# A change to a kernel

A Trainium2 kernel in raw Bass. Each change is traced through the code before it is run; then its result is given, and at the end why.

## The inputs

From the reference program:

~~~python
kernel_name = 'mk_conv_seq_d1_conv_nchw128_1a1f66'
_drawn_inputs = setup_inputs
def setup_inputs(seed: int = 0):
    np.random.seed(seed)
    _w = jnp.asarray
    def _rec_inputs():
        import jax
        import jax.numpy as jnp
        _gk = jax.random.key(seed)
        x = -0.0003957 + 1 * jax.random.normal(jax.random.fold_in(_gk, 1), (32, 128, 56, 56), jnp.float32)
        return x
    x = _rec_inputs()
    def _L0_conv_setup():
        import jax, jax.numpy as jnp
        import numpy as np
        POOL_K = 8
        THRESH = 0.05
        EPS = 1e-05
        def _round_ste(x):
            return x + jax.lax.stop_gradient(jnp.round(x) - x)
        def _quant_act_uint(x, scale, bits):
            n = 2.0 ** bits - 1.0
            return jnp.clip(_round_ste(x / scale), 0.0, n) * scale
        def _quant_weight_per_oc(w, bits):
            n = 2.0 ** (bits - 1) - 1.0
            s = jnp.max(jnp.abs(w), axis=(1, 2, 3), keepdims=True) / n
            return jnp.clip(_round_ste(w / s), -n, n) * s
        def _conv(x, w):
            return jax.lax.conv_general_dilated(x, w, window_strides=(1, 1), padding=((1, 1), (1, 1)), dimension_numbers=('NCHW', 'OIHW', 'NCHW'))
        def _predictor_mask(x):
            B, C, H, W = x.shape
            pooled = x.reshape(B, C, H // POOL_K, POOL_K, W // POOL_K, POOL_K).mean(axis=(3, 5))
            m = pooled >= THRESH
            m = jnp.repeat(jnp.repeat(m, POOL_K, axis=2), POOL_K, axis=3)
            return jax.lax.stop_gradient(m)
        key = jax.random.key(seed)
        k1, k2, k3 = jax.random.split(key, 3)
        x = jax.random.normal(k1, (32, 128, 56, 56), jnp.float32)
        w_high = jax.random.normal(k2, (128, 128, 3, 3), jnp.float32) * 0.05
        w_low = jax.random.normal(k3, (128, 128, 3, 3), jnp.float32) * 0.05
        return {'x': x, 'w_high': w_high, 'w_low': w_low, 'act_scale_high': jnp.float32(0.02), 'act_scale_low': jnp.float32(0.04)}
    _L0_conv_all = _L0_conv_setup()
    _L0_conv_in = {k: v for k, v in _L0_conv_all.items() if k in ('w_high', 'w_low', 'act_scale_high', 'act_scale_low', )}
    del _L0_conv_all
    return {
        "x": x,
        "L0_conv_w_high": _L0_conv_in["w_high"],
        "L0_conv_w_low": _L0_conv_in["w_low"],
        "L0_conv_act_scale_high": _L0_conv_in["act_scale_high"],
        "L0_conv_act_scale_low": _L0_conv_in["act_scale_low"],
    }
def setup_inputs(seed=0):
    import zlib
    import numpy as np
    out = dict(_drawn_inputs(seed))
    spreads = {}
    factors = {}
    for name, (base, spread) in spreads.items():
        noise = np.random.default_rng([zlib.crc32(name.encode()), seed]).standard_normal(out[name].shape)
        drawn = base * np.exp(spread * noise) if base else spread * noise
        out[name] = jnp.asarray(drawn.astype(out[name].dtype))
    for name, factor in factors.items():
        out[name] = (out[name] * factor).astype(out[name].dtype)
    return out
~~~

## The kernel

This version passes the check below.

~~~python
from contextlib import ExitStack
import concourse.bass as bass
from concourse import mybir
ALU = mybir.AluOpType
ACT = mybir.ActivationFunctionType
AX = mybir.AxisListType
F32 = mybir.dt.float32
F16 = mybir.dt.float16
I16 = mybir.dt.int16
U8 = mybir.dt.uint8
POOL = 8
THRESH = 0.05
EPS = 1e-5
TAPS = 9
BITS = {"h": (8, 8), "l": (4, 4)}
def conv_program(nc, x, w_high, w_low, scale_high, scale_low, y):
    B, C, H, W = x.shape
    OC = w_high.shape[0]
    P = 128
    assert C == P and OC == P and H == 56 and W % POOL == 0 and B % 2 == 0 and B >= 6
    BY, BX = H // POOL, W // POOL
    HW = H * W
    ROWS = POOL
    N = ROWS * W
    assert N <= 512
    PITCH = W + 2
    PLANE = (H + 2) * PITCH + 4
    PAIRS = 4
    BANDS = (("direct", 16), ("winograd", 0), ("direct", 40), ("winograd", 24), ("direct", 48))
    WINO = [row for kind, row in BANDS if kind == "winograd"]
    NW = len(WINO)
    WSTEP = (WINO[1] - WINO[0]) * PITCH
    UNITS = [(row, j) for kind, row in BANDS for j in ((None,) if kind == "direct" else range(4))]
    NU = len(UNITS)
    FIRST_STORE = 24
    FIRST_APPLY = 4
    POOL_PARTS = ((0, 1), (1, 2), (2, 3), (3, BY))
    HALVED = BY - 3
    EXTRA = 2 * 3
    MATS = TAPS + EXTRA
    BORDERS = 4 * 6
    xd = x.rearrange("b c h w -> b c (h w)")
    yd = y.rearrange("b c h w -> b c (h w)")
    with ExitStack() as ctx:
        def sb(name, shape, dt):
            return ctx.enter_context(nc.sbuf_tensor(name, shape, dt))
        def sem(name):
            return ctx.enter_context(nc.semaphore(name))
        psum = ctx.enter_context(nc.psum_tensor("psum", [P, 2 * PAIRS, 512], F32))
        xbuf = [sb(f"xbuf{p}", [P, HW], F32) for p in range(2)]
        ybuf = [sb(f"ybuf{p}", [P, HW], F32) for p in range(2)]
        rounded = {k: sb(f"rounded_{k}", [P, HW], t) for k, t in (("h", U8), ("l", I16))}
        clipped = {k: sb(f"clipped_{k}", [P, HW], F16) for k in "hl"}
        plane = {k: [sb(f"plane_{k}{p}", [P, PLANE], F16) for p in range(2)] for k in "hl"}
        v03 = {k: [sb(f"v03_{k}{p}", [P, NW, (2 * ROWS + 1) * PITCH + 4], F16) for p in range(2)] for k in "hl"}
        v1 = {k: [sb(f"v1_{k}{p}", [P, NW, ROWS * PITCH + 4], F16) for p in range(2)] for k in "hl"}
        v2 = {k: [sb(f"v2_{k}{p}", [P, NW, ROWS * PITCH + 4], F16) for p in range(2)] for k in "hl"}
        half_sum = sb("half_sum", [P, HALVED, POOL // 2 * W], F32)
        pooled = sb("pooled", [P, BY * BX], F32)
        chosen = {k: sb(f"chosen_{k}", [P, BY * BX], F16) for k in "hl"}
        mask = {k: sb(f"mask_{k}", [P, BY, W], F16) for k in "hl"}
        parts = [sb(f"parts{w}", [P, 4, N], F32) for w in range(NW)]
        sums = [sb(f"sums{w}", [P, 2, N], F32) for w in range(NW)]
        PART_AT = (0, 2, 3, 1)
        wraw = {k: sb(f"wraw_{k}", [P, C, TAPS], F32) for k in "hl"}
        wint = {k: sb(f"wint_{k}", [P, C, TAPS], I16) for k in "hl"}
        wq = {k: sb(f"wq_{k}", [P, MATS, C], F16) for k in "hl"}
        g02 = {k: sb(f"g02_{k}", [P, 3, C], F16) for k in "hl"}
        half_g1 = {k: sb(f"half_g1_{k}", [P, 3, C], F16) for k in "hl"}
        wT = {k: sb(f"wT_{k}", [P, MATS, OC], F16) for k in "hl"}
        ident = sb("ident", [P, P], F16)
        zero = sb("zero", [P, 1], F16)
        act_scale = {k: sb(f"act_scale_{k}", [P, 1], F32) for k in "hl"}
        inv_act = {k: sb(f"inv_act_{k}", [P, 1], F32) for k in "hl"}
        eps_int = {k: sb(f"eps_int_{k}", [P, 1], I16) for k in "hl"}
        q_eps = {k: sb(f"q_eps_{k}", [P, 1], F32) for k in "hl"}
        neg_q_eps = {k: sb(f"neg_q_eps_{k}", [P, 1], F32) for k in "hl"}
        w_max = {k: sb(f"w_max_{k}", [P, 1], F32) for k in "hl"}
        w_scale = {k: sb(f"w_scale_{k}", [P, 1], F32) for k in "hl"}
        w_inv = {k: sb(f"w_inv_{k}", [P, 1], F32) for k in "hl"}
        w_sum = {k: sb(f"w_sum_{k}", [P, 1], F32) for k in "hl"}
        out_scale = {k: sb(f"out_scale_{k}", [P, 1], F32) for k in "hl"}
        neg_out_scale = {k: sb(f"neg_out_scale_{k}", [P, 1], F32) for k in "hl"}
        bias_part = {k: sb(f"bias_part_{k}", [P, 1], F32) for k in "hl"}
        bias = sb("bias", [P, 1], F32)
        s_scales = sem("scales_loaded")
        s_w = {k: sem(f"w_loaded_{k}") for k in "hl"}
        s_ident = sem("ident_ready")
        s_chain = sem("setup_chain")
        s_act = sem("act_scales_ready")
        s_border = sem("borders_ready")
        s_out_scales = sem("out_scales_ready")
        s_wq = {k: sem(f"wq_ready_{k}") for k in "hl"}
        s_wt = {k: sem(f"w_transposed_{k}") for k in "hl"}
        s_wT = {k: sem(f"wT_ready_{k}") for k in "hl"}
        s_x = [sem(f"x_loaded{p}") for p in range(2)]
        s_half = sem("half_sums_ready")
        s_pooled = sem("x_pooled")
        s_chosen = sem("blocks_chosen")
        s_mask = sem("masks_ready")
        s_round = {k: sem(f"rounded_ready_{k}") for k in "hl"}
        s_clip = {k: sem(f"clipped_ready_{k}") for k in "hl"}
        s_plane = {k: sem(f"plane_ready_{k}") for k in "hl"}
        s_v = {k: sem(f"v_ready_{k}") for k in "hl"}
        s_high = sem("high_product")
        s_low = sem("low_product")
        s_part = sem("high_scaled")
        s_both = sem("both_scaled")
        s_sums = sem("sums_ready")
        s_merged = sem("band_merged")
        s_stored = [sem(f"y_stored{p}") for p in range(2)]
        block = ctx.enter_context(nc.Block())
        def rows(buf, at, count, step=1):
            return buf[:, at:at + count * step * PITCH].rearrange("p (h s w) -> p h s w", s=step, w=PITCH)[:, :, 0, 0:W]
        def moving(k, p, row, j, t):
            if j is None:
                return rows(plane[k][p], (row + t // 3) * PITCH + 1 + t % 3, ROWS)
            w = WINO.index(row)
            if j in (1, 2):
                return rows((v1, v2)[j - 1][k][p][:, w, :], 1 + t, ROWS)
            return rows(v03[k][p][:, w, :], (j // 3) * PITCH + 1 + t, ROWS, 2)
        def stationary(k, j, t):
            if j is None:
                return wT[k][:, t, :]
            return wT[k][:, {0: 0, 1: TAPS, 2: TAPS + 3, 3: 6}[j] + t, :]
        def first_image(n):
            return isinstance(n, int) and n == 0
        def early(n):
            return isinstance(n, int) and n < 2
        def loaded(i):
            return 16 * i + 16
        def over_images(eng, body):
            body(0, 0, 2)
            body(0, 1, 2)
            with eng.Fori(1, B // 2 - 1) as i:
                body(i, 0, 2)
                body(i, 1, 2)
            body(B // 2 - 1, 0, 1)
            body(B // 2 - 1, 1, 0)
        @block.sync
        def _(sp):
            for k, scale in (("h", scale_high), ("l", scale_low)):
                sp.dma_start(act_scale[k][:, :], scale.to_broadcast([P, 1])).then_inc(s_scales, 16)
            sp.dma_start(wraw["h"][:, :, :].rearrange("p c t -> p (c t)"),
                         w_high.rearrange("o c a b -> o (c a b)")).then_inc(s_w["h"], 16)
            sp.dma_start(xbuf[0][:, :], xd[0, :, :]).then_inc(s_x[0], 16)
            sp.dma_start(wraw["l"][:, :, :].rearrange("p c t -> p (c t)"),
                         w_low.rearrange("o c a b -> o (c a b)")).then_inc(s_w["l"], 16)
            sp.dma_start(xbuf[1][:, :], xd[1, :, :]).then_inc(s_x[1], 16)
            def load(i, p):
                n = 2 * (i - 1) + p
                sp.wait_ge(s_pooled, held(i, len(POOL_PARTS) * (n + 1)))
                sp.wait_ge(s_round["l"], held(i, 2 * n + 2))
                sp.wait_ge(s_round["h"], held(i, 2 * n + 2))
                sp.dma_start(xbuf[p][:, :], xd[bass.ds(2 * i + p, 1), :, :].rearrange("b c n -> (b c) n")
                             ).then_inc(s_x[p], 16)
            def held(i, value):
                return value if isinstance(i, int) else sp.snap(value)
            def step(i, p, ahead, last=False):
                n = 2 * i + p
                cut = FIRST_STORE * W
                all_units, all_bands = held(i, n * NU + NU), held(i, n * NW + NW)
                sp.wait_ge(s_merged, n * NW + 1)
                sp.dma_start(yd[bass.ds(n, 1), :, 0:cut].rearrange("b c n -> (b c) n"),
                             ybuf[p][:, 0:cut]).then_inc(s_stored[p], 16)
                if ahead:
                    load(i + 1 + p, 1 - p)
                sp.wait_ge(s_merged, all_bands)
                if not last:
                    sp.wait_ge(s_both, all_units)
                    sp.dma_start(yd[bass.ds(n, 1), :, cut:HW].rearrange("b c n -> (b c) n"),
                                 ybuf[p][:, cut:HW]).then_inc(s_stored[p], 16)
                else:
                    tail = BANDS[-1][1] * W
                    sp.dma_start(yd[n, :, cut:tail], ybuf[p][:, cut:tail]).then_inc(s_stored[p], 16)
                    sp.wait_ge(s_both, all_units)
                    sp.dma_start(yd[n, :, tail:HW], ybuf[p][:, tail:HW]).then_inc(s_stored[p], 16)
            load(1, 0)
            with sp.Fori(0, B // 2 - 2) as i:
                step(i, 0, True)
                step(i, 1, True)
            step(B // 2 - 2, 0, True)
            step(B // 2 - 2, 1, False)
            step(B // 2 - 1, 0, False)
            step(B // 2 - 1, 1, False, last=True)
            sp.wait_ge(s_stored[0], 32 * (B // 2))
            sp.wait_ge(s_stored[1], 32 * (B // 2) + 16)
        @block.gpsimd
        def _(pool):
            nc.gpsimd.memset(zero[:, :], 0.0).then_inc(s_ident, 1)
            nc.gpsimd.memset(ident[:, :], 0.0).then_inc(s_ident, 1)
            pool.wait_ge(s_ident, 2)
            nc.gpsimd.affine_select(out=ident[:, :], in_=ident[:, :], compare_op=ALU.not_equal, fill=1.0,
                                    base=0, pattern=[[-1, P]], channel_multiplier=1).then_inc(s_ident, 1)
            pool.wait_ge(s_act, 1)
            for k in "hl":
                for p in range(2):
                    top = plane[k][p][:, 0:PITCH + 2]
                    sides = plane[k][p][:, 2 * PITCH:(H + 1) * PITCH].rearrange("p (h w) -> p h w", w=PITCH)[:, :, 0:2]
                    bottom = plane[k][p][:, (H + 1) * PITCH:PLANE]
                    for part in (top, sides, bottom):
                        shape = list(part.shape)
                        src = zero[:, :].to_broadcast(shape) if len(shape) == 2 else \
                            zero[:, :].unsqueeze(2).to_broadcast(shape)
                        nc.gpsimd.tensor_scalar(part, src, neg_q_eps[k][:, 0:1], None, ALU.add
                                                ).then_inc(s_border, 1)
                    for buf, at in ((v03, 2 * ROWS * PITCH), (v2, ROWS * PITCH)):
                        nc.gpsimd.memset(buf[k][p][:, :, at:at + 2], 0.0).then_inc(s_border, 1)
                    closing = v1[k][p][:, :, ROWS * PITCH:ROWS * PITCH + 2]
                    nc.gpsimd.tensor_scalar(closing, zero[:, :].unsqueeze(2).to_broadcast(list(closing.shape)),
                                            neg_q_eps[k][:, 0:1], 2.0, ALU.add, ALU.mult).then_inc(s_border, 1)
            def half_sums(i, p):
                n = 2 * i + p
                pool.wait_ge(s_x[p], loaded(i))
                if not first_image(n):
                    pool.wait_ge(s_pooled, len(POOL_PARTS) * n)
                halves = xbuf[p][:, (BY - HALVED) * POOL * W:HW].rearrange("p (a y w) -> p a y w", a=HALVED, y=2)
                nc.gpsimd.tensor_tensor(half_sum[:, :, :], halves[:, :, 0, :], halves[:, :, 1, :], ALU.add
                                        ).then_inc(s_half, 1)
            def merge(n, p, w):
                last_unit = UNITS.index((WINO[w], 3))
                part = parts[w]
                pool.wait_ge(s_both, n * NU + last_unit + 1)
                if not first_image(n):
                    pool.wait_ge(s_merged, (n - 1) * NW + w + 1)
                for e, op in enumerate((ALU.add, ALU.subtract)):
                    nc.gpsimd.tensor_tensor(sums[w][:, e, :], part[:, PART_AT[1], :], part[:, PART_AT[2], :], op
                                            ).then_inc(s_sums, 1)
                pool.wait_ge(s_sums, 2 * (n * NW + w + 1))
                out = ybuf[p][:, WINO[w] * W:(WINO[w] + 2 * ROWS) * W]
                nc.gpsimd.tensor_tensor(out.rearrange("p (h e w) -> p e h w", e=2, w=W),
                                        part[:, 0:2, :].rearrange("p e (h w) -> p e h w", w=W),
                                        sums[w][:, :, :].rearrange("p e (h w) -> p e h w", w=W), ALU.add
                                        ).then_inc(s_merged, 1)
            half_sums(0, 0)
            half_sums(0, 1)
            def body(i, p, after):
                n = 2 * i + p
                if not early(n):
                    pool.wait_ge(s_stored[p], 32 * i)
                merge(n, p, 0)
                if after == 2:
                    half_sums(i + 1, p)
                merge(n, p, 1)
            over_images(pool, body)
        @block.tensor
        def _(pe):
            pe.wait_ge(s_ident, 3)
            for n, k in enumerate("hl"):
                pe.wait_ge(s_wq[k], 4)
                for t in range(MATS):
                    bank = psum[:, 2 * n + t // 8, :].bitcast(F16)
                    last = nc.tensor.transpose(bank[:, (t % 8) * OC:(t % 8 + 1) * OC], wq[k][:, t, :], ident[:, :])
                    if t == 7 or t == MATS - 1:
                        last.then_inc(s_wt[k], 1)
            for k in "hl":
                pe.wait_ge(s_wT[k], 2)
            pe.wait_ge(s_border, BORDERS)
            def body(i, p, _):
                n = 2 * i + p
                for u, (row, j) in enumerate(UNITS):
                    pair = u % PAIRS
                    back = PAIRS if u >= PAIRS else NU - max(c for c in range(NU) if c % PAIRS == pair) + u
                    if u >= PAIRS or not first_image(n):
                        pe.wait_ge(s_both, n * NU + u - back + 1)
                    for k, done in (("h", s_high), ("l", s_low)):
                        if u == 0:
                            pe.wait_ge(s_plane[k], 2 * n + 2)
                        if j == 0 and row == WINO[0]:
                            pe.wait_ge(s_v[k], 3 * n + 3)
                        count = TAPS if j is None else 3
                        for t in range(count):
                            last = nc.tensor.matmul(psum[:, 2 * pair + (k == "l"), 0:N], stationary(k, j, t),
                                                    moving(k, p, row, j, t), start=(t == 0), stop=(t == count - 1))
                        last.then_inc(done, 1)
            over_images(pe, body)
        @block.scalar
        def _(act):
            def cut(part):
                at = FIRST_APPLY * POOL * W
                return slice(0, at) if part == 0 else slice(at, HW)
            def quantise(k, i, p, part):
                n = 2 * i + p
                if part == 0:
                    act.wait_ge(s_x[p], loaded(i))
                    if not first_image(n):
                        act.wait_ge(s_clip[k], 2 * n)
                nc.scalar.activation(rounded[k][:, cut(part)], xbuf[p][:, cut(part)], ACT.Relu,
                                     scale=inv_act[k][:, 0:1]).then_inc(s_round[k], 1)
            def shift_high(n, part):
                act.wait_ge(s_round["h"], 2 * n + part + 1)
                if part == 0 and not first_image(n):
                    act.wait_ge(s_plane["h"], 2 * n)
                nc.scalar.activation(clipped["h"][:, cut(part)], rounded["h"][:, cut(part)], ACT.Identity,
                                     bias=neg_q_eps["h"][:, 0:1]).then_inc(s_clip["h"], 1)
            def masks(n):
                act.wait_ge(s_chosen, 2 * n + 2)
                for k in "hl":
                    if not first_image(n):
                        act.wait_ge(s_plane[k], 2 * n)
                    nc.scalar.copy(mask[k][:, :, :].rearrange("p a (b x) -> p (a b) x", x=POOL),
                                   chosen[k][:, :].unsqueeze(2).to_broadcast([P, BY * BX, POOL])
                                   ).then_inc(s_mask, 1)
            act.wait_ge(s_act, 1)
            for part in range(2):
                quantise("h", 0, 0, part)
            for part in range(2):
                shift_high(0, part)
            for part in range(2):
                quantise("l", 0, 0, part)
            masks(0)
            for part in range(2):
                quantise("l", 0, 1, part)
            for n, k in enumerate("hl"):
                for m, (t0, t1) in enumerate(((0, 8), (8, MATS))):
                    act.wait_ge(s_wt[k], m + 1)
                    bank = psum[:, 2 * n + m, :].bitcast(F16)
                    nc.scalar.copy(wT[k][:, t0:t1, :], bank[:, 0:(t1 - t0) * OC].rearrange("p (t o) -> p t o", o=OC)
                                   ).then_inc(s_wT[k], 1)
            act.wait_ge(s_out_scales, 1)
            def next_image(u, i, p):
                if u == 0:
                    masks(2 * i + p)
                    quantise("h", i, p, 0)
                    quantise("h", i, p, 1)
                if u == 3:
                    shift_high(2 * i + p, 0)
                if u == 5:
                    shift_high(2 * i + p, 1)
            def second_next_image(u, i, p):
                if u == 8:
                    quantise("l", i, p, 0)
                if u == 10:
                    quantise("l", i, p, 1)
            def body(i, p, after):
                n = 2 * i + p
                for u, (row, j) in enumerate(UNITS):
                    if after:
                        next_image(u, i + p, 1 - p)
                    if after == 2:
                        second_next_image(u, i + 1, p)
                    if u == 0 and not early(n):
                        act.wait_ge(s_stored[p], 32 * i)
                    if j == 0 and not first_image(n):
                        act.wait_ge(s_merged, (n - 1) * NW + WINO.index(row) + 1)
                    dst = ybuf[p][:, row * W:row * W + N] if j is None else parts[WINO.index(row)][:, PART_AT[j], :]
                    act.wait_ge(s_high, n * NU + u + 1)
                    nc.scalar.activation(dst, psum[:, 2 * (u % PAIRS), 0:N], ACT.Identity,
                                         bias=0.0 if j in (1, 2) else bias[:, 0:1],
                                         scale=(neg_out_scale if j == 3 else out_scale)["h"][:, 0:1]
                                         ).then_inc(s_part, 1)
            over_images(act, body)
        @block.vector
        def _(dve):
            chain = [0]
            def link(ins):
                chain[0] += 1
                ins.then_inc(s_chain, 1)
                dve.wait_ge(s_chain, chain[0])
            dve.wait_ge(s_scales, 32)
            for k in "hl":
                top = 2.0 ** BITS[k][0] - 1.0
                link(nc.vector.reciprocal(inv_act[k][:, :], act_scale[k][:, :]))
                link(nc.vector.tensor_scalar(eps_int[k][:, :], inv_act[k][:, :], EPS, 0.0, ALU.mult, ALU.max))
                link(nc.vector.tensor_scalar(q_eps[k][:, :], eps_int[k][:, :], top, None, ALU.min))
                last = nc.vector.tensor_scalar(neg_q_eps[k][:, :], q_eps[k][:, :], -1.0, None, ALU.mult)
                if k == "h":
                    link(last)
                else:
                    last.then_inc(s_act, 1)
            def quantise_weights(k):
                top = 2.0 ** (BITS[k][1] - 1) - 1.0
                dve.wait_ge(s_w[k], 16)
                link(nc.vector.tensor_reduce(w_max[k][:, :], wraw[k][:, :, :].rearrange("p c t -> p (c t)"), AX.X,
                                             ALU.max, apply_absolute_value=True))
                link(nc.vector.tensor_scalar(w_scale[k][:, :], w_max[k][:, :], 1.0 / top, None, ALU.mult))
                link(nc.vector.reciprocal(w_inv[k][:, :], w_scale[k][:, :]))
                link(nc.vector.tensor_scalar(wint[k][:, :, :], wraw[k][:, :, :], w_inv[k][:, 0:1], None, ALU.mult))
                nc.vector.tensor_scalar(wq[k][:, 0:TAPS, :].rearrange("p t c -> p c t"), wint[k][:, :, :], top, -top,
                                        ALU.min, ALU.max).then_inc(s_wq[k], 1)
                dve.wait_ge(s_wq[k], 1)
                nc.vector.tensor_tensor(g02[k][:, :, :], wq[k][:, 0:3, :], wq[k][:, 6:9, :], ALU.add
                                        ).then_inc(s_chain, 1)
                chain[0] += 1
                link(nc.vector.tensor_scalar(half_g1[k][:, :, :], wq[k][:, 3:6, :], 0.5, None, ALU.mult))
                for m, op in enumerate((ALU.add, ALU.subtract)):
                    at = TAPS + 3 * m
                    nc.vector.scalar_tensor_tensor(wq[k][:, at:at + 3, :], g02[k][:, :, :], 0.5, half_g1[k][:, :, :],
                                                   ALU.mult, op).then_inc(s_wq[k], 1)
                link(nc.vector.tensor_reduce(w_sum[k][:, :], wq[k][:, 0:TAPS, :].rearrange("p t c -> p (t c)"), AX.X,
                                             ALU.add))
                link(nc.vector.tensor_tensor(out_scale[k][:, :], w_scale[k][:, :], act_scale[k][:, :], ALU.mult))
                link(nc.vector.tensor_scalar(neg_out_scale[k][:, :], out_scale[k][:, :], -1.0, None, ALU.mult))
                link(nc.vector.tensor_tensor(bias_part[k][:, :], w_sum[k][:, :], q_eps[k][:, :], ALU.mult))
                nc.vector.tensor_tensor(bias_part[k][:, :], bias_part[k][:, :], out_scale[k][:, :], ALU.mult
                                        ).then_inc(s_wq[k], 1)
            def pool_image(i, p, part):
                a0, a1 = POOL_PARTS[part]
                if part == 0:
                    dve.wait_ge(s_x[p], loaded(i))
                if a1 == BY:
                    dve.wait_ge(s_half, 2 * i + p + 1)
                    blocks = half_sum[:, :, :].rearrange("p a (y b x) -> p a b y x", b=BX, x=POOL)
                else:
                    blocks = xbuf[p][:, a0 * POOL * W:a1 * POOL * W].rearrange(
                        "p (a y b x) -> p a b y x", y=POOL, b=BX, x=POOL)
                nc.vector.tensor_reduce(pooled[:, a0 * BX:a1 * BX].rearrange("p (a b) -> p a b", b=BX), blocks,
                                        AX.XY, ALU.add).then_inc(s_pooled, 1)
            def choose(n):
                dve.wait_ge(s_pooled, len(POOL_PARTS) * (n + 1))
                if not first_image(n):
                    dve.wait_ge(s_mask, 2 * n)
                for k, op in (("h", ALU.is_ge), ("l", ALU.is_lt)):
                    nc.vector.tensor_scalar(chosen[k][:, :], pooled[:, :], 1.0 / POOL ** 2, THRESH, ALU.mult, op
                                            ).then_inc(s_chosen, 1)
            def clip_low(n):
                dve.wait_ge(s_round["l"], 2 * n + 2)
                nc.vector.tensor_scalar(clipped["l"][:, :], rounded["l"][:, :], 2.0 ** BITS["l"][0] - 1.0,
                                        q_eps["l"][:, 0:1], ALU.min, ALU.subtract).then_inc(s_clip["l"], 2)
            def apply_mask(k, n, p, part):
                a0, a1 = ((0, FIRST_APPLY), (FIRST_APPLY, BY))[part]
                if part == 0:
                    dve.wait_ge(s_clip[k], 2 * n + 2)
                    dve.wait_ge(s_mask, 2 * n + 2)
                    if not early(n):
                        dve.wait_ge(s_low, (n - 1) * NU)
                inside = rows(plane[k][p], PITCH + 2 + a0 * POOL * PITCH, (a1 - a0) * POOL)
                nc.vector.tensor_tensor(
                    inside.rearrange("p (a y) w -> p a y w", y=POOL),
                    clipped[k][:, a0 * POOL * W:a1 * POOL * W].rearrange("p (a y w) -> p a y w", y=POOL, w=W),
                    mask[k][:, a0:a1, :].unsqueeze(2).to_broadcast([P, a1 - a0, POOL, W]),
                    ALU.mult).then_inc(s_plane[k], 1)
            def transform(k, n, p, which):
                dve.wait_ge(s_plane[k], 2 * n + 2)
                def source(r, count, step):
                    flat = plane[k][p][:, :]
                    at = (WINO[0] + r) * PITCH
                    if step == 1:
                        return bass.AP(flat.tensor, flat.offset + at, [list(flat.ap[0]), [WSTEP, NW], [1, count * PITCH]])
                    return bass.AP(flat.tensor, flat.offset + at,
                                   [list(flat.ap[0]), [WSTEP, NW], [step * PITCH, count], [1, PITCH]])
                if which == 0:
                    nc.vector.tensor_tensor(v03[k][p][:, :, 0:2 * ROWS * PITCH], source(0, 2 * ROWS, 1),
                                            source(2, 2 * ROWS, 1), ALU.subtract).then_inc(s_v[k], 1)
                else:
                    dst, op = ((v1, ALU.add), (v2, ALU.subtract))[which - 1]
                    nc.vector.tensor_tensor(
                        dst[k][p][:, :, 0:ROWS * PITCH].rearrange("p b (h w) -> p b h w", w=PITCH),
                        source(2, ROWS, 2), source(1, ROWS, 2), op).then_inc(s_v[k], 1)
            quantise_weights("h")
            for part in range(len(POOL_PARTS)):
                pool_image(0, 0, part)
            choose(0)
            clip_low(0)
            for k in "hl":
                for part in range(2):
                    apply_mask(k, 0, 0, part)
                if k == "h":
                    quantise_weights("l")
                    dve.wait_ge(s_wq["l"], 4)
                    nc.vector.tensor_tensor(bias[:, :], bias_part["h"][:, :], bias_part["l"][:, :], ALU.add
                                            ).then_inc(s_out_scales, 1)
            for k in "hl":
                if k == "h":
                    dve.wait_ge(s_border, BORDERS)
                for which in range(3):
                    transform(k, 0, 0, which)
            for part in range(len(POOL_PARTS)):
                pool_image(0, 1, part)
            choose(1)
            def next_image(u, i, p):
                m = 2 * i + p
                if u == 0:
                    clip_low(m)
                    apply_mask("l", m, p, 0)
                    apply_mask("l", m, p, 1)
                if u in (1, 2):
                    transform("l", m, p, u)
                if u == 5:
                    apply_mask("h", m, p, 0)
                    apply_mask("h", m, p, 1)
                    transform("h", m, p, 0)
                if u in (6, 7):
                    transform("h", m, p, u - 5)
                if u == 10:
                    transform("l", m, p, 0)
            def second_next_image(u, i, p):
                if u in (3, 4):
                    pool_image(i, p, u - 3)
                if u in (8, 9):
                    pool_image(i, p, u - 6)
                if u == 10:
                    choose(2 * i + p)
            def body(i, p, after):
                n = 2 * i + p
                for u, (row, j) in enumerate(UNITS):
                    if after == 2:
                        second_next_image(u, i + 1, p)
                    if after:
                        next_image(u, i + p, 1 - p)
                    dve.wait_ge(s_low, n * NU + u + 1)
                    dve.wait_ge(s_part, n * NU + u + 1)
                    part = ybuf[p][:, row * W:row * W + N] if j is None else parts[WINO.index(row)][:, PART_AT[j], :]
                    nc.vector.scalar_tensor_tensor(part, psum[:, 2 * (u % PAIRS) + 1, 0:N],
                                                   (neg_out_scale if j == 3 else out_scale)["l"][:, 0:1],
                                                   part, ALU.mult, ALU.add).then_inc(s_both, 1)
            over_images(dve, body)
def kernel(x, L0_conv_w_high, L0_conv_w_low, L0_conv_act_scale_high, L0_conv_act_scale_low):
    import numpy as np
    import concourse.bacc as bacc
    from concourse.bass_utils import run_bass_kernel_spmd
    nc = bacc.Bacc("TRN2", target_bir_lowering=False, num_devices=1)
    arrays, args = {}, []
    for name, a in (("x", x), ("w_high", L0_conv_w_high), ("w_low", L0_conv_w_low),
                    ("act_scale_high", L0_conv_act_scale_high), ("act_scale_low", L0_conv_act_scale_low)):
        a = np.ascontiguousarray(a)
        if a.ndim < 2:
            a = a.reshape(1, 1)
        arrays[name] = a
        args.append(nc.dram_tensor(name, a.shape, mybir.dt.from_np(a.dtype), kind="ExternalInput").ap())
    b, _, h, w = arrays["x"].shape
    y = nc.dram_tensor("y", (b, arrays["w_high"].shape[0], h, w), F32, kind="ExternalOutput").ap()
    conv_program(nc, *args, y)
    result = run_bass_kernel_spmd(nc, [arrays], core_ids=[0])
    return result.results[0]["y"]
~~~

## The check

Each version is built for the chip and then run in the instruction-level simulator with its race detector on. The run must end, and the outputs must be finite and agree with the reference within bounds. A version can fail by a data race, a semaphore race, a deadlock, NaN or inf, wrong values, a read of memory that it has not written, or a refusal by the build. The simulator fills memory that was never written with NaN and refuses most reads of bytes that still belong to an earlier tile.

## Change 1, to the kernel above

~~~diff
--- before.py
+++ after.py
@@ -38,7 +38,7 @@
     HALVED = BY - 3
     EXTRA = 2 * 3
     MATS = TAPS + EXTRA
-    BORDERS = 4 * 6
+    BORDERS = 2 * 6
     xd = x.rearrange("b c h w -> b c (h w)")
     yd = y.rearrange("b c h w -> b c (h w)")
     with ExitStack() as ctx:
@@ -65,11 +65,12 @@
         wraw = {k: sb(f"wraw_{k}", [P, C, TAPS], F32) for k in "hl"}
         wint = {k: sb(f"wint_{k}", [P, C, TAPS], I16) for k in "hl"}
         wq = {k: sb(f"wq_{k}", [P, MATS, C], F16) for k in "hl"}
-        g02 = {k: sb(f"g02_{k}", [P, 3, C], F16) for k in "hl"}
-        half_g1 = {k: sb(f"half_g1_{k}", [P, 3, C], F16) for k in "hl"}
+        half_g = sb("half_g", [P, TAPS, C], F16)
+        half_g02 = sb("half_g02", [P, 3, C], F16)
         wT = {k: sb(f"wT_{k}", [P, MATS, OC], F16) for k in "hl"}
         ident = sb("ident", [P, P], F16)
         zero = sb("zero", [P, 1], F16)
+        warm = sb("warm", [P, 1], F16)
         act_scale = {k: sb(f"act_scale_{k}", [P, 1], F32) for k in "hl"}
         inv_act = {k: sb(f"inv_act_{k}", [P, 1], F32) for k in "hl"}
         eps_int = {k: sb(f"eps_int_{k}", [P, 1], I16) for k in "hl"}
@@ -86,9 +87,10 @@
         s_scales = sem("scales_loaded")
         s_w = {k: sem(f"w_loaded_{k}") for k in "hl"}
         s_ident = sem("ident_ready")
-        s_chain = sem("setup_chain")
+        s_chain = {e: sem(f"setup_chain_{e}") for e in ("vector", "gpsimd")}
+        s_w_inv = {k: sem(f"w_inv_ready_{k}") for k in "hl"}
         s_act = sem("act_scales_ready")
-        s_border = sem("borders_ready")
+        s_border = [sem(f"borders_ready{p}") for p in range(2)]
         s_out_scales = sem("out_scales_ready")
         s_wq = {k: sem(f"wq_ready_{k}") for k in "hl"}
         s_wt = {k: sem(f"w_transposed_{k}") for k in "hl"}
@@ -108,6 +110,8 @@
         s_both = sem("both_scaled")
         s_sums = sem("sums_ready")
         s_merged = sem("band_merged")
+        s_last_sums = sem("last_sums_ready")
+        s_last_merged = sem("last_band_merged")
         s_stored = [sem(f"y_stored{p}") for p in range(2)]
         block = ctx.enter_context(nc.Block())
         def rows(buf, at, count, step=1):
@@ -137,16 +141,48 @@
                 body(i, 1, 2)
             body(B // 2 - 1, 0, 1)
             body(B // 2 - 1, 1, 0)
+        TURN_BANK = {"h": 2 * PAIRS - 4, "l": 2 * PAIRS - 2}
+        def setup_link(eng, name):
+            count = [0]
+            def link(ins):
+                count[0] += 1
+                ins.then_inc(s_chain[name], 1)
+                eng.wait_ge(s_chain[name], count[0])
+            return link
+        def integer_weights(eng, ops, link, k):
+            top = 2.0 ** (BITS[k][1] - 1) - 1.0
+            eng.wait_ge(s_w_inv[k], 1)
+            link(ops.tensor_scalar(wint[k][:, :, :], wraw[k][:, :, :], w_inv[k][:, 0:1], 1.0, ALU.mult, ALU.mult))
+            ops.tensor_scalar(wq[k][:, 0:TAPS, :].rearrange("p t c -> p c t"), wint[k][:, :, :], top, -top,
+                              ALU.min, ALU.max).then_inc(s_wq[k], 1)
+            eng.wait_ge(s_wq[k], 1)
+            if k == "l":
+                eng.wait_ge(s_wq["h"], 3)
+            link(ops.tensor_scalar(half_g[:, :, :], wq[k][:, 0:TAPS, :], 0.5, 1.0, ALU.mult, ALU.mult))
+            link(ops.tensor_tensor(half_g02[:, :, :], half_g[:, 0:3, :], half_g[:, 6:9, :], ALU.add))
+            for m, op in enumerate((ALU.add, ALU.subtract)):
+                at = TAPS + 3 * m
+                ops.tensor_tensor(wq[k][:, at:at + 3, :], half_g02[:, :, :], half_g[:, 3:6, :], op
+                                  ).then_inc(s_wq[k], 1)
+        def merge(eng, ops, p, w, summed, summed_count, merged):
+            for e, op in enumerate((ALU.add, ALU.subtract)):
+                ops.tensor_tensor(sums[w][:, e, :], parts[w][:, PART_AT[1], :], parts[w][:, PART_AT[2], :], op
+                                  ).then_inc(summed, 1)
+            eng.wait_ge(summed, summed_count)
+            out = ybuf[p][:, WINO[w] * W:(WINO[w] + 2 * ROWS) * W]
+            ops.tensor_tensor(out.rearrange("p (h e w) -> p e h w", e=2, w=W),
+                              parts[w][:, 0:2, :].rearrange("p e (h w) -> p e h w", w=W),
+                              sums[w][:, :, :].rearrange("p e (h w) -> p e h w", w=W), ALU.add
+                              ).then_inc(merged, 1)
         @block.sync
         def _(sp):
             for k, scale in (("h", scale_high), ("l", scale_low)):
                 sp.dma_start(act_scale[k][:, :], scale.to_broadcast([P, 1])).then_inc(s_scales, 16)
-            sp.dma_start(wraw["h"][:, :, :].rearrange("p c t -> p (c t)"),
-                         w_high.rearrange("o c a b -> o (c a b)")).then_inc(s_w["h"], 16)
-            sp.dma_start(xbuf[0][:, :], xd[0, :, :]).then_inc(s_x[0], 16)
-            sp.dma_start(wraw["l"][:, :, :].rearrange("p c t -> p (c t)"),
-                         w_low.rearrange("o c a b -> o (c a b)")).then_inc(s_w["l"], 16)
-            sp.dma_start(xbuf[1][:, :], xd[1, :, :]).then_inc(s_x[1], 16)
+            for k, w in (("h", w_high), ("l", w_low)):
+                sp.dma_start(wraw[k][:, :, :].rearrange("p c t -> p (c t)"),
+                             w.rearrange("o c a b -> o (c a b)")).then_inc(s_w[k], 16)
+            for p in range(2):
+                sp.dma_start(xbuf[p][:, :], xd[p, :, :]).then_inc(s_x[p], 16)
             def load(i, p):
                 n = 2 * (i - 1) + p
                 sp.wait_ge(s_pooled, held(i, len(POOL_PARTS) * (n + 1)))
@@ -165,13 +201,14 @@
                              ybuf[p][:, 0:cut]).then_inc(s_stored[p], 16)
                 if ahead:
                     load(i + 1 + p, 1 - p)
-                sp.wait_ge(s_merged, all_bands)
                 if not last:
+                    sp.wait_ge(s_merged, all_bands)
                     sp.wait_ge(s_both, all_units)
                     sp.dma_start(yd[bass.ds(n, 1), :, cut:HW].rearrange("b c n -> (b c) n"),
                                  ybuf[p][:, cut:HW]).then_inc(s_stored[p], 16)
                 else:
                     tail = BANDS[-1][1] * W
+                    sp.wait_ge(s_last_merged, 1)
                     sp.dma_start(yd[n, :, cut:tail], ybuf[p][:, cut:tail]).then_inc(s_stored[p], 16)
                     sp.wait_ge(s_both, all_units)
                     sp.dma_start(yd[n, :, tail:HW], ybuf[p][:, tail:HW]).then_inc(s_stored[p], 16)
@@ -193,8 +230,8 @@
             nc.gpsimd.affine_select(out=ident[:, :], in_=ident[:, :], compare_op=ALU.not_equal, fill=1.0,
                                     base=0, pattern=[[-1, P]], channel_multiplier=1).then_inc(s_ident, 1)
             pool.wait_ge(s_act, 1)
-            for k in "hl":
-                for p in range(2):
+            def borders(p):
+                for k in "hl":
                     top = plane[k][p][:, 0:PITCH + 2]
                     sides = plane[k][p][:, 2 * PITCH:(H + 1) * PITCH].rearrange("p (h w) -> p h w", w=PITCH)[:, :, 0:2]
                     bottom = plane[k][p][:, (H + 1) * PITCH:PLANE]
@@ -202,13 +239,13 @@
                         shape = list(part.shape)
                         src = zero[:, :].to_broadcast(shape) if len(shape) == 2 else \
                             zero[:, :].unsqueeze(2).to_broadcast(shape)
-                        nc.gpsimd.tensor_scalar(part, src, neg_q_eps[k][:, 0:1], None, ALU.add
-                                                ).then_inc(s_border, 1)
+                        nc.gpsimd.tensor_scalar(part, src, neg_q_eps[k][:, 0:1], 1.0, ALU.add, ALU.mult
+                                                ).then_inc(s_border[p], 1)
                     for buf, at in ((v03, 2 * ROWS * PITCH), (v2, ROWS * PITCH)):
-                        nc.gpsimd.memset(buf[k][p][:, :, at:at + 2], 0.0).then_inc(s_border, 1)
+                        nc.gpsimd.memset(buf[k][p][:, :, at:at + 2], 0.0).then_inc(s_border[p], 1)
                     closing = v1[k][p][:, :, ROWS * PITCH:ROWS * PITCH + 2]
                     nc.gpsimd.tensor_scalar(closing, zero[:, :].unsqueeze(2).to_broadcast(list(closing.shape)),
-                                            neg_q_eps[k][:, 0:1], 2.0, ALU.add, ALU.mult).then_inc(s_border, 1)
+                                            neg_q_eps[k][:, 0:1], 2.0, ALU.add, ALU.mult).then_inc(s_border[p], 1)
             def half_sums(i, p):
                 n = 2 * i + p
                 pool.wait_ge(s_x[p], loaded(i))
@@ -217,45 +254,38 @@
                 halves = xbuf[p][:, (BY - HALVED) * POOL * W:HW].rearrange("p (a y w) -> p a y w", a=HALVED, y=2)
                 nc.gpsimd.tensor_tensor(half_sum[:, :, :], halves[:, :, 0, :], halves[:, :, 1, :], ALU.add
                                         ).then_inc(s_half, 1)
-            def merge(n, p, w):
-                last_unit = UNITS.index((WINO[w], 3))
-                part = parts[w]
-                pool.wait_ge(s_both, n * NU + last_unit + 1)
+            def merge_band(n, p, w):
+                pool.wait_ge(s_both, n * NU + UNITS.index((WINO[w], 3)) + 1)
                 if not first_image(n):
                     pool.wait_ge(s_merged, (n - 1) * NW + w + 1)
-                for e, op in enumerate((ALU.add, ALU.subtract)):
-                    nc.gpsimd.tensor_tensor(sums[w][:, e, :], part[:, PART_AT[1], :], part[:, PART_AT[2], :], op
-                                            ).then_inc(s_sums, 1)
-                pool.wait_ge(s_sums, 2 * (n * NW + w + 1))
-                out = ybuf[p][:, WINO[w] * W:(WINO[w] + 2 * ROWS) * W]
-                nc.gpsimd.tensor_tensor(out.rearrange("p (h e w) -> p e h w", e=2, w=W),
-                                        part[:, 0:2, :].rearrange("p e (h w) -> p e h w", w=W),
-                                        sums[w][:, :, :].rearrange("p e (h w) -> p e h w", w=W), ALU.add
-                                        ).then_inc(s_merged, 1)
+                merge(pool, nc.gpsimd, p, w, s_sums, 2 * (n * NW + w + 1), s_merged)
+            borders(0)
+            integer_weights(pool, nc.gpsimd, setup_link(pool, "gpsimd"), "l")
             half_sums(0, 0)
+            borders(1)
             half_sums(0, 1)
             def body(i, p, after):
                 n = 2 * i + p
                 if not early(n):
                     pool.wait_ge(s_stored[p], 32 * i)
-                merge(n, p, 0)
+                merge_band(n, p, 0)
                 if after == 2:
                     half_sums(i + 1, p)
-                merge(n, p, 1)
+                if after:
+                    merge_band(n, p, 1)
             over_images(pool, body)
         @block.tensor
         def _(pe):
             pe.wait_ge(s_ident, 3)
-            for n, k in enumerate("hl"):
-                pe.wait_ge(s_wq[k], 4)
+            def turn_weights(k):
+                pe.wait_ge(s_wq[k], 3)
                 for t in range(MATS):
-                    bank = psum[:, 2 * n + t // 8, :].bitcast(F16)
+                    bank = psum[:, TURN_BANK[k] + t // 8, :].bitcast(F16)
                     last = nc.tensor.transpose(bank[:, (t % 8) * OC:(t % 8 + 1) * OC], wq[k][:, t, :], ident[:, :])
                     if t == 7 or t == MATS - 1:
                         last.then_inc(s_wt[k], 1)
-            for k in "hl":
-                pe.wait_ge(s_wT[k], 2)
-            pe.wait_ge(s_border, BORDERS)
+            turn_weights("h")
+            turn_weights("l")
             def body(i, p, _):
                 n = 2 * i + p
                 for u, (row, j) in enumerate(UNITS):
@@ -265,6 +295,10 @@
                         pe.wait_ge(s_both, n * NU + u - back + 1)
                     for k, done in (("h", s_high), ("l", s_low)):
                         if u == 0:
+                            if first_image(n):
+                                pe.wait_ge(s_wT[k], 2)
+                            if early(n):
+                                pe.wait_ge(s_border[p], BORDERS)
                             pe.wait_ge(s_plane[k], 2 * n + 2)
                         if j == 0 and row == WINO[0]:
                             pe.wait_ge(s_v[k], 3 * n + 3)
@@ -301,22 +335,24 @@
                     nc.scalar.copy(mask[k][:, :, :].rearrange("p a (b x) -> p (a b) x", x=POOL),
                                    chosen[k][:, :].unsqueeze(2).to_broadcast([P, BY * BX, POOL])
                                    ).then_inc(s_mask, 1)
+            def turned_weights(k):
+                for m, (t0, t1) in enumerate(((0, 8), (8, MATS))):
+                    act.wait_ge(s_wt[k], m + 1)
+                    bank = psum[:, TURN_BANK[k] + m, :].bitcast(F16)
+                    nc.scalar.copy(wT[k][:, t0:t1, :], bank[:, 0:(t1 - t0) * OC].rearrange("p (t o) -> p t o", o=OC)
+                                   ).then_inc(s_wT[k], 1)
+            act.wait_ge(s_ident, 2)
+            nc.scalar.activation(warm[:, :], zero[:, :], ACT.Relu)
             act.wait_ge(s_act, 1)
+            turned_weights("h")
             for part in range(2):
                 quantise("h", 0, 0, part)
-            for part in range(2):
-                shift_high(0, part)
-            for part in range(2):
-                quantise("l", 0, 0, part)
+            shift_high(0, 0)
             masks(0)
+            shift_high(0, 1)
+            turned_weights("l")
             for part in range(2):
                 quantise("l", 0, 1, part)
-            for n, k in enumerate("hl"):
-                for m, (t0, t1) in enumerate(((0, 8), (8, MATS))):
-                    act.wait_ge(s_wt[k], m + 1)
-                    bank = psum[:, 2 * n + m, :].bitcast(F16)
-                    nc.scalar.copy(wT[k][:, t0:t1, :], bank[:, 0:(t1 - t0) * OC].rearrange("p (t o) -> p t o", o=OC)
-                                   ).then_inc(s_wT[k], 1)
             act.wait_ge(s_out_scales, 1)
             def next_image(u, i, p):
                 if u == 0:
@@ -352,11 +388,7 @@
             over_images(act, body)
         @block.vector
         def _(dve):
-            chain = [0]
-            def link(ins):
-                chain[0] += 1
-                ins.then_inc(s_chain, 1)
-                dve.wait_ge(s_chain, chain[0])
+            link = setup_link(dve, "vector")
             dve.wait_ge(s_scales, 32)
             for k in "hl":
                 top = 2.0 ** BITS[k][0] - 1.0
@@ -368,32 +400,21 @@
                     link(last)
                 else:
                     last.then_inc(s_act, 1)
-            def quantise_weights(k):
-                top = 2.0 ** (BITS[k][1] - 1) - 1.0
+            def weight_scales(k):
                 dve.wait_ge(s_w[k], 16)
                 link(nc.vector.tensor_reduce(w_max[k][:, :], wraw[k][:, :, :].rearrange("p c t -> p (c t)"), AX.X,
                                              ALU.max, apply_absolute_value=True))
-                link(nc.vector.tensor_scalar(w_scale[k][:, :], w_max[k][:, :], 1.0 / top, None, ALU.mult))
-                link(nc.vector.reciprocal(w_inv[k][:, :], w_scale[k][:, :]))
-                link(nc.vector.tensor_scalar(wint[k][:, :, :], wraw[k][:, :, :], w_inv[k][:, 0:1], None, ALU.mult))
-                nc.vector.tensor_scalar(wq[k][:, 0:TAPS, :].rearrange("p t c -> p c t"), wint[k][:, :, :], top, -top,
-                                        ALU.min, ALU.max).then_inc(s_wq[k], 1)
-                dve.wait_ge(s_wq[k], 1)
-                nc.vector.tensor_tensor(g02[k][:, :, :], wq[k][:, 0:3, :], wq[k][:, 6:9, :], ALU.add
-                                        ).then_inc(s_chain, 1)
-                chain[0] += 1
-                link(nc.vector.tensor_scalar(half_g1[k][:, :, :], wq[k][:, 3:6, :], 0.5, None, ALU.mult))
-                for m, op in enumerate((ALU.add, ALU.subtract)):
-                    at = TAPS + 3 * m
-                    nc.vector.scalar_tensor_tensor(wq[k][:, at:at + 3, :], g02[k][:, :, :], 0.5, half_g1[k][:, :, :],
-                                                   ALU.mult, op).then_inc(s_wq[k], 1)
+                link(nc.vector.tensor_scalar(w_scale[k][:, :], w_max[k][:, :], 1.0 / (2.0 ** (BITS[k][1] - 1) - 1.0),
+                                             None, ALU.mult))
+                nc.vector.reciprocal(w_inv[k][:, :], w_scale[k][:, :]).then_inc(s_w_inv[k], 1)
+            def output_scales(k):
+                dve.wait_ge(s_wq[k], 3)
                 link(nc.vector.tensor_reduce(w_sum[k][:, :], wq[k][:, 0:TAPS, :].rearrange("p t c -> p (t c)"), AX.X,
                                              ALU.add))
                 link(nc.vector.tensor_tensor(out_scale[k][:, :], w_scale[k][:, :], act_scale[k][:, :], ALU.mult))
                 link(nc.vector.tensor_scalar(neg_out_scale[k][:, :], out_scale[k][:, :], -1.0, None, ALU.mult))
                 link(nc.vector.tensor_tensor(bias_part[k][:, :], w_sum[k][:, :], q_eps[k][:, :], ALU.mult))
-                nc.vector.tensor_tensor(bias_part[k][:, :], bias_part[k][:, :], out_scale[k][:, :], ALU.mult
-                                        ).then_inc(s_wq[k], 1)
+                link(nc.vector.tensor_tensor(bias_part[k][:, :], bias_part[k][:, :], out_scale[k][:, :], ALU.mult))
             def pool_image(i, p, part):
                 a0, a1 = POOL_PARTS[part]
                 if part == 0:
@@ -447,24 +468,25 @@
                     nc.vector.tensor_tensor(
                         dst[k][p][:, :, 0:ROWS * PITCH].rearrange("p b (h w) -> p b h w", w=PITCH),
                         source(2, ROWS, 2), source(1, ROWS, 2), op).then_inc(s_v[k], 1)
-            quantise_weights("h")
+            weight_scales("h")
+            integer_weights(dve, nc.vector, link, "h")
+            weight_scales("l")
             for part in range(len(POOL_PARTS)):
                 pool_image(0, 0, part)
             choose(0)
+            nc.vector.tensor_scalar(rounded["l"][:, :], xbuf[0][:, :], inv_act["l"][:, 0:1], 0.0, ALU.mult, ALU.max
+                                    ).then_inc(s_round["l"], 2)
             clip_low(0)
             for k in "hl":
                 for part in range(2):
                     apply_mask(k, 0, 0, part)
-                if k == "h":
-                    quantise_weights("l")
-                    dve.wait_ge(s_wq["l"], 4)
-                    nc.vector.tensor_tensor(bias[:, :], bias_part["h"][:, :], bias_part["l"][:, :], ALU.add
-                                            ).then_inc(s_out_scales, 1)
+            dve.wait_ge(s_border[0], BORDERS)
             for k in "hl":
-                if k == "h":
-                    dve.wait_ge(s_border, BORDERS)
                 for which in range(3):
                     transform(k, 0, 0, which)
+                output_scales(k)
+            nc.vector.tensor_tensor(bias[:, :], bias_part["h"][:, :], bias_part["l"][:, :], ALU.add
+                                    ).then_inc(s_out_scales, 1)
             for part in range(len(POOL_PARTS)):
                 pool_image(0, 1, part)
             choose(1)
@@ -504,6 +526,13 @@
                     nc.vector.scalar_tensor_tensor(part, psum[:, 2 * (u % PAIRS) + 1, 0:N],
                                                    (neg_out_scale if j == 3 else out_scale)["l"][:, 0:1],
                                                    part, ALU.mult, ALU.add).then_inc(s_both, 1)
+                    if not after and (row, j) == (WINO[-1], 3):
+                        merge_last(n, p)
+            def merge_last(n, p):
+                w = NW - 1
+                dve.wait_ge(s_both, n * NU + UNITS.index((WINO[w], 3)) + 1)
+                dve.wait_ge(s_merged, (n - 1) * NW + w + 1)
+                merge(dve, nc.vector, p, w, s_last_sums, 2, s_last_merged)
             over_images(dve, body)
 def kernel(x, L0_conv_w_high, L0_conv_w_low, L0_conv_act_scale_high, L0_conv_act_scale_low):
     import numpy as np
~~~

### Trace

1. The hunks in order.
   - `BORDERS` drops from 24 to 12.
   - `g02` and `half_g1` become shared `half_g` and `half_g02`, and `warm` is new.
   - `s_chain` is split per engine, `s_border` is split per parity, and `s_w_inv`, `s_last_sums` and `s_last_merged` are new.
   - `TURN_BANK`, `setup_link`, `integer_weights` and a generic `merge` appear.
   - Both weight loads now precede both x loads.
   - The last store waits on `s_last_merged`.
   - Pool fills borders per parity, quantises the low weights, and skips the final band merge.
   - PE transposes into banks 4..7, and its waits move into unit 0.
   - ACT is reordered and loses the image-0 low quantisation.
   - DVE takes that quantisation and the final merge. Weight scales and output scales are split.

2. Space. Four 768-byte buffers (3072 B) leave; `half_g` at 2304 B and `half_g02` at 768 B arrive, with a 2-byte `warm`. Growth is negligible.

3. Shared `half_g`: can Pool overwrite it while DVE still reads it for "h"? DVE's `s_wq["h"]` counts 1 after the nine taps, then 2 and 3 from the last two tensor ops, which are the final readers of `half_g` and `half_g02`. Pool executes `eng.wait_ge(s_wq["h"], 3)` before its first `half_g` write. Within each engine, `link` separates `half_g` from `half_g02` and from the final pair. This closes.

4. Weight values. Halves of integers up to 127 are exact in fp16. `half_g02` reaches 127 and the final sum 190.5; fp16 spacing there is 0.125. The algebra 0.5(g0+g2) ± 0.5 g1 is unchanged. The factors of 1.0 alter nothing. Pool touches only SBUF here. `w_inv["l"]` is written by DVE with `s_w_inv["l"]`, after DVE waited for `wraw["l"]`, so Pool's `wraw` read is covered too.

5. Transposes. MATS = 15, so "h" fills banks 4 and 5 and "l" banks 6 and 7. PE waits `s_wq[k]` ≥ 3, and all three increments are needed for slots 0:9, 9:12 and 12:15. ACT copies bank 4 after `s_wt` = 1 while PE writes bank 5. Can a matmul reach bank 4 too soon? Unit 2 is the first user; unit 0 of image 0 has already waited `s_wT["h"]` ≥ 2 and `s_wT["l"]` ≥ 2. Units 0 and 1 use banks 0..3, untouched before. The transposes and units 0 and 1 share no bank.

6. Setup cycles. DVE runs scales h, integers h, scales l without waiting for another compute engine. Pool runs borders(0), integers l, then `half_sums(0, 0)`. DVE's fourth pool part needs `s_half` ≥ 1, supplied there. ACT waits for `s_wt["h"]`, then quantises h, shifts part 0, needs `s_chosen` ≥ 2 for masks, and shifts part 1. DVE's `choose(0)` precedes its wait for clipped h. ACT's turned l needs Pool and PE only. `quantise("l", 0, 1, 0)` needs `s_clip["l"]` ≥ 2, given by `clip_low(0)`. Pool's `half_sums(0, 1)` needs `s_pooled` ≥ 4, already reachable. No cycle.

7. Low quantisation on DVE. `rounded["l"]` is written after `pool_image` waited `s_x[0]` ≥ 16, with +2 on `s_round["l"]`. `clip_low(0)` waits for 2. ACT adds its next two only after `s_clip["l"]` ≥ 2, so counts 2 and 4 have ordered sources. `load(1, 0)` still waits both round counters before replacing `xbuf[0]`. Values are near 5/0.04 = 125 at most, far inside int16. Max with 0 equals Relu.

8. Output scales. `output_scales(k)` waits `s_wq[k]` ≥ 3, and each result is linked, including the in-place `bias_part` product. The bias sum increments `s_out_scales`, which ACT awaits. DVE's own later use of `out_scale["l"]` is behind a link.

9. Borders of parity 0. Per parity: 2 keys × (3 plane parts + 2 memsets + 1 closing) = 12 = `BORDERS`. DVE waits `s_border[0]` before image-0 transforms. PE waits `s_border[p]` for images 0 and 1.

10. Borders of parity 1. Image 1 is transformed in body(0, 0) at u = 1: `source` reads whole pitches of `plane["l"][1]`, side columns included, yet DVE never waits `s_border[1]`. PE's wait for unit 0 of image 0 names `s_border[0]`, so `s_low` ≥ 1 gives nothing. Is there another path? Pool issues `borders(1)` and then `half_sums(0, 1)`, whose increment makes `s_half` = 2. DVE's `pool_image(0, 1, 3)` waits `s_half` ≥ 2 before any image-1 transform. The Trainium skill's GPSIMD page says completion needs all eight cores with writes drained, and that a core starts N+1 only after finishing its share of N. Thus completion of `half_sums(0, 1)` on all cores follows every core's share of `borders(1)`. The page's warning concerns a following Pool instruction that reads another core's partitions; here the reader is DVE behind the later instruction's full completion. Ordered, though only through Pool's in-order work.

11. Final merge, n = 31. Units are direct 16 (0), winograd 0 (1..4), direct 40 (5), winograd 24 (6..9), direct 48 (10), so NU = 11. After unit 9 DVE waits `s_both` ≥ 341 + 10 = 351, its own ten updates. It waits `s_merged` ≥ 62, meaning image 30's band 1 is merged, freeing `sums[1]`. Pool at n = 31 merges only band 0, reaching 63. Rows 24..39 of `ybuf[1]` were released to ACT by its `s_stored[1]` wait, and `s_part` carries that to DVE. Two sums then `s_last_sums` ≥ 2 before the final add. `merge_last` is defined before `over_images` is called.

12. Last store. SP waits `s_merged` ≥ 63 for rows 0..23; that merge waited `s_both` through unit 4, which includes unit 0. Rows 24..47 wait `s_last_merged` ≥ 1, which follows unit 9 and hence direct 40. Rows 48..55 wait all units. Image 30 has `after` = 1, so Pool still merges both bands and `all_bands` = 62 arrives. A middle image n = 2i+p keeps `s_sums` waits of 2(2n+w+1), matching all increments.

13. `warm`: ACT waits `s_ident` ≥ 2, which needs both memsets, so `zero` is written; `warm` is never read.

14. No fault remains certain. The riskiest access is DVE's image-1 transform over `plane[k][1]` borders, closed by `pool_image(0, 1, 3)` waiting `s_half` ≥ 2 behind `borders(1)` on Pool. If the race detector demands an explicit count there, a data race would be the outcome. The forecast is a pass.

Verdict before the run: it passes the check (chance of passing: 77 in 100).

### Result

The version passed the check.

## Why change 1 passed

A near version failed with a semaphore race:

~~~text
SemaphoreRace: DVE (I-2103) increments semaphore 136:sums_ready from 126 to 127 and is not ordered after Pool (I-378)'s wait for it >= 126, which can be met by Pool (I-375) (incremented it to 125), Pool (I-376) (incremented it to 126) and also by Pool (I-375) (incremented it to 125) and this update: on hardware the wait may pass after either.
~~~

From that version to this one (the hunks that bear on the fault; one other is left out):

~~~diff
--- before.py
+++ after.py
@@ -111,4 +111,6 @@
         s_sums = sem("sums_ready")
         s_merged = sem("band_merged")
+        s_last_sums = sem("last_sums_ready")
+        s_last_merged = sem("last_band_merged")
         s_stored = [sem(f"y_stored{p}") for p in range(2)]
         block = ctx.enter_context(nc.Block())
@@ -163,4 +165,14 @@
                 ops.tensor_tensor(wq[k][:, at:at + 3, :], half_g02[:, :, :], half_g[:, 3:6, :], op
                                   ).then_inc(s_wq[k], 1)
+        def merge(eng, ops, p, w, summed, summed_count, merged):
+            for e, op in enumerate((ALU.add, ALU.subtract)):
+                ops.tensor_tensor(sums[w][:, e, :], parts[w][:, PART_AT[1], :], parts[w][:, PART_AT[2], :], op
+                                  ).then_inc(summed, 1)
+            eng.wait_ge(summed, summed_count)
+            out = ybuf[p][:, WINO[w] * W:(WINO[w] + 2 * ROWS) * W]
+            ops.tensor_tensor(out.rearrange("p (h e w) -> p e h w", e=2, w=W),
+                              parts[w][:, 0:2, :].rearrange("p e (h w) -> p e h w", w=W),
+                              sums[w][:, :, :].rearrange("p e (h w) -> p e h w", w=W), ALU.add
+                              ).then_inc(merged, 1)
         @block.sync
         def _(sp):
@@ -190,6 +202,6 @@
                 if ahead:
                     load(i + 1 + p, 1 - p)
-                sp.wait_ge(s_merged, all_bands)
                 if not last:
+                    sp.wait_ge(s_merged, all_bands)
                     sp.wait_ge(s_both, all_units)
                     sp.dma_start(yd[bass.ds(n, 1), :, cut:HW].rearrange("b c n -> (b c) n"),
@@ -197,4 +209,5 @@
                 else:
                     tail = BANDS[-1][1] * W
+                    sp.wait_ge(s_last_merged, 1)
                     sp.dma_start(yd[n, :, cut:tail], ybuf[p][:, cut:tail]).then_inc(s_stored[p], 16)
                     sp.wait_ge(s_both, all_units)
@@ -242,19 +255,9 @@
                 nc.gpsimd.tensor_tensor(half_sum[:, :, :], halves[:, :, 0, :], halves[:, :, 1, :], ALU.add
                                         ).then_inc(s_half, 1)
-            def merge(n, p, w):
-                last_unit = UNITS.index((WINO[w], 3))
-                part = parts[w]
-                pool.wait_ge(s_both, n * NU + last_unit + 1)
+            def merge_band(n, p, w):
+                pool.wait_ge(s_both, n * NU + UNITS.index((WINO[w], 3)) + 1)
                 if not first_image(n):
                     pool.wait_ge(s_merged, (n - 1) * NW + w + 1)
-                for e, op in enumerate((ALU.add, ALU.subtract)):
-                    nc.gpsimd.tensor_tensor(sums[w][:, e, :], part[:, PART_AT[1], :], part[:, PART_AT[2], :], op
-                                            ).then_inc(s_sums, 1)
-                pool.wait_ge(s_sums, 2 * (n * NW + w + 1))
-                out = ybuf[p][:, WINO[w] * W:(WINO[w] + 2 * ROWS) * W]
-                nc.gpsimd.tensor_tensor(out.rearrange("p (h e w) -> p e h w", e=2, w=W),
-                                        part[:, 0:2, :].rearrange("p e (h w) -> p e h w", w=W),
-                                        sums[w][:, :, :].rearrange("p e (h w) -> p e h w", w=W), ALU.add
-                                        ).then_inc(s_merged, 1)
+                merge(pool, nc.gpsimd, p, w, s_sums, 2 * (n * NW + w + 1), s_merged)
             borders(0)
             integer_weights(pool, nc.gpsimd, setup_link(pool, "gpsimd"), "l")
@@ -530,13 +533,5 @@
                 dve.wait_ge(s_both, n * NU + UNITS.index((WINO[w], 3)) + 1)
                 dve.wait_ge(s_merged, (n - 1) * NW + w + 1)
-                for e, op in enumerate((ALU.add, ALU.subtract)):
-                    nc.vector.tensor_tensor(sums[w][:, e, :], parts[w][:, PART_AT[1], :], parts[w][:, PART_AT[2], :],
-                                            op).then_inc(s_sums, 1)
-                dve.wait_ge(s_sums, 2 * (n * NW + w + 1))
-                out = ybuf[p][:, WINO[w] * W:(WINO[w] + 2 * ROWS) * W]
-                nc.vector.tensor_tensor(out.rearrange("p (h e w) -> p e h w", e=2, w=W),
-                                        parts[w][:, 0:2, :].rearrange("p e (h w) -> p e h w", w=W),
-                                        sums[w][:, :, :].rearrange("p e (h w) -> p e h w", w=W), ALU.add
-                                        ).then_inc(s_merged, 1)
+                merge(dve, nc.vector, p, w, s_last_sums, 2, s_last_merged)
             over_images(dve, body)
 def kernel(x, L0_conv_w_high, L0_conv_w_low, L0_conv_act_scale_high, L0_conv_act_scale_low):
~~~

The easiest place to break is the last image's band 1, which `merge_last` moves to DVE while Pool still merges band 0. In the near version both engines incremented `s_sums`. Pool waits there for `2 * (n * NW + w + 1)`, with n = 31 and w = 0: 126, meant to be met by its own increments to 125 and 126. DVE first waits `s_both` ≥ 351 and `s_merged` ≥ 62. Neither says that Pool has passed its wait for 126 or that Pool's own increment to 126 is done. The message says that DVE's increment is "not ordered after" Pool's wait; it is not ordered after Pool's increment to 126 either, so 125 plus DVE's update could also meet the wait. Pool could then add while one half of `sums[0]` is unfinished.

This version calls `merge(dve, nc.vector, p, w, s_last_sums, 2, s_last_merged)`, so only Pool increments `s_sums`, to 126, and only DVE increments `s_last_sums`, to 2. `s_merged` is split likewise: Pool takes it to 63, and SP's wait for 63 has no DVE source. A race on the near version's shared `s_merged` is likely, but not run separately.

The data order of the two sums comes from the two DVE waits: 351 completes `parts[1]`, and 62 says Pool finished reading `sums[1]` and `parts[1]` for image 30. SP's store of rows 24 to 47 waits `s_last_merged` ≥ 1.

On a chip. No chip run of this version is shown, and a pass in the simulator leaves that open.

The trace in hindsight. The forecast was right. Steps 11 and 12 carry it: they recount 351, 62 and 63 correctly, but never ask whether another engine's increment could meet Pool's wait for 126, the fault that the separate semaphores prevent.

Step 6 is false where it says "ACT's turned l needs Pool and PE only": Pool's `integer_weights` for "l" waits `s_w_inv["l"]` ≥ 1 and `s_wq["h"]` ≥ 3, both incremented by DVE. DVE issues these before any wait on another compute engine, so there is still no cycle.

Step 14's doubt about image 1's borders is settled for the checker: `pool_image(0, 1, 3)` waiting `s_half` ≥ 2 suffices there.

To carry over. When the last instance of a step moves to another engine, check every wait on each counter it increments: where a wait is meant to be met by the old engine's own increments alone, the new increment can stand in for one of them unless it is ordered after that wait, or after the increments that it counted, even where the data accesses are ordered.
